# A change to a kernel

A Trainium2 kernel in raw Bass for eight cores. Each change is traced through the code before it is run; then its result is given, and at the end why.

## The inputs

From the reference program:

~~~python
kernel_name = 'mk_prb_d1_jaxref_1024_1404c6'
def setup_inputs(seed: int = 0):
    np.random.seed(seed)
    _w = jnp.asarray
    def _L0_attn_setup():
        import jax, jax.numpy as jnp
        import numpy as np
        D_MODEL = 1024
        N_HEADS = 16
        D_LATENT = 256
        HEAD_DIM = D_MODEL // N_HEADS
        def apply_rope(x):
            B, T, H, D = x.shape
            inv_freq = 1.0 / 10000.0 ** (jnp.arange(0, D, 2, dtype=jnp.float32) / D)
            t = jnp.arange(T, dtype=jnp.float32)
            freqs = t[:, None] * inv_freq[None, :]
            sin_f = jnp.sin(freqs)[None, :, None, :]
            cos_f = jnp.cos(freqs)[None, :, None, :]
            x1, x2 = jnp.split(x, 2, axis=-1)
            return jnp.concatenate([x1 * cos_f - x2 * sin_f, x1 * sin_f + x2 * cos_f], axis=-1)
        key = jax.random.key(seed)
        ks = jax.random.split(key, 10)
        B, T = (4, 4096)
        s = lambda fan_in: 1.0 / np.sqrt(fan_in)
        return {'x': jax.random.normal(ks[0], (B, T, D_MODEL), dtype=jnp.float32), 'Wq': jax.random.normal(ks[1], (D_MODEL, D_MODEL), dtype=jnp.float32) * s(D_MODEL), 'bq': jnp.zeros((D_MODEL,), jnp.float32), 'Wdown': jax.random.normal(ks[2], (D_MODEL, D_LATENT), dtype=jnp.float32) * s(D_MODEL), 'bdown': jnp.zeros((D_LATENT,), jnp.float32), 'Wup': jax.random.normal(ks[3], (D_LATENT, 2 * D_MODEL), dtype=jnp.float32) * s(D_LATENT), 'bup': jnp.zeros((2 * D_MODEL,), jnp.float32), 'Wout': jax.random.normal(ks[4], (D_MODEL, D_MODEL), dtype=jnp.float32) * s(D_MODEL), 'bout': jnp.zeros((D_MODEL,), jnp.float32)}
    _L0_attn_in = _L0_attn_setup()
    def _L0_ffn_setup():
        import jax, jax.numpy as jnp
        import numpy as np
        B, S, D, E = (2, 2048, 1024, 8)
        key = jax.random.key(seed)
        ks = jax.random.split(key, 5)
        x = jax.random.normal(ks[0], (B, S, D), dtype=jnp.float32)
        router_w = jax.random.normal(ks[1], (E, D), dtype=jnp.float32) * 0.02
        router_b = jnp.zeros((E,), dtype=jnp.float32)
        expert_w = jax.random.normal(ks[2], (E, D, D), dtype=jnp.float32) * 0.02
        expert_b = jnp.zeros((E, D), dtype=jnp.float32)
        return {'x': x, 'router_w': router_w, 'router_b': router_b, 'expert_w': expert_w, 'expert_b': expert_b}
    _L0_ffn_in = _L0_ffn_setup()
    _d = {
        "L0_attn_x": _L0_attn_in["x"],
        "L0_attn_Wq": _L0_attn_in["Wq"],
        "L0_attn_bq": _L0_attn_in["bq"],
        "L0_attn_Wdown": _L0_attn_in["Wdown"],
        "L0_attn_bdown": _L0_attn_in["bdown"],
        "L0_attn_Wup": _L0_attn_in["Wup"],
        "L0_attn_bup": _L0_attn_in["bup"],
        "L0_attn_Wout": _L0_attn_in["Wout"],
        "L0_attn_bout": _L0_attn_in["bout"],
        "L0_ffn_router_w": _L0_ffn_in["router_w"],
        "L0_ffn_router_b": _L0_ffn_in["router_b"],
        "L0_ffn_expert_w": _L0_ffn_in["expert_w"],
        "L0_ffn_expert_b": _L0_ffn_in["expert_b"],
    }
    _x0 = _d["L0_attn_x"]
    _d["L0_attn_x"] = jax.random.normal(jax.random.fold_in(jax.random.key(seed), 1), (8, 4096, 1024), dtype=_x0.dtype)
    del _x0
    return _d
~~~

## The kernel

This version passes the check below. Parts that the changes do not touch are left out, as marked.

~~~python
import numpy as np
import concourse.bass as bass
import concourse.mybir as mybir
from concourse.bass_utils import run_bass_kernel_spmd
F32 = mybir.dt.float32
BF16 = mybir.dt.bfloat16
I32 = mybir.dt.int32
AF = mybir.ActivationFunctionType
ALU = mybir.AluOpType
AX = mybir.AxisListType
NCORES = 8
T_ALL = 4096
TOK = 256
NT = T_ALL // TOK
NTILE = 39
EROWS = 4096
TABROWS = 8 * EROWS + 128
def build_core():
    nc = bass.Bass("TRN2", target_bir_lowering=False)
    def din(name, shape, dt=F32):
        return nc.dram_tensor(name, shape, dt, kind="ExternalInput").ap()
    x_d = din("x", [T_ALL, 1024])
# ... lines 23 to 33 left out
    out_d = nc.dram_tensor("out", [T_ALL + 256, 1024], F32, kind="ExternalOutput").ap()
    xs_d = nc.dram_tensor("xs", [T_ALL + 1, 1024], BF16).ap()
    tab_d = nc.dram_tensor("tab", [TABROWS, 2], I32).ap()
    EXP0 = 16512
    cur = [EXP0 + 8 * 16384]
    def at(name, shape, dt, offset):
        return nc.alloc_sbuf_tensor_at(name, shape, dt, offset=offset)
    def new(name, shape, dt):
        n = 1
        for s in shape[1:]:
            n *= s
        n *= 2 if dt == BF16 else 4
        o = cur[0]
        cur[0] += (n + 31) // 32 * 32
        assert cur[0] <= 229368, cur[0]
        return at(name, shape, dt, o)
    def hi(c):
        return EXP0 + 8192 * c + 4096
# ... lines 52 to 130 left out
    par39 = new("par39", [128, NTILE], F32)
    idf = new("idf", [128, NTILE], F32)
    gate = new("gate", [128, NTILE], F32)
    idxg = new("idxg", [128, NTILE], I32)
    idxs = new("idxs", [128, NTILE], I32)
# ... lines 136 to 148 left out
    NG = 6
# ... lines 150 to 153 left out
    mrow = new("mrow", [64, 256], I32)
    midf = at("midf", [64, 128], F32, M0 + 1280)
    mgf = at("mgf", [64, 128], F32, M0 + 1792)
    X2O = sf_off(nc, x2b[0])
    yb = [at("y%d" % b, [128, 1024], F32, X2O + 4096 * b) for b in range(4)]
# ... lines 159 to 161 left out
    with ExitStack() as st:
        e = st.enter_context
        ps = e(nc.psum_tensor("ps", [128, 4096], F32))
        ps_bf = ps[:].bitcast(BF16)
        def sem(n):
            return e(nc.semaphore(n))
# ... lines 168 to 212 left out
        a_ava = sem("a_ava")
        a_avb = sem("a_avb")
        a_apply = sem("a_apply")
        a_v = sem("a_v")
        a_rp = sem("a_rp")
        a_exp = sem("a_exp")
        a_vst = sem("a_vst")
        a_gexp = sem("a_gexp")
        a_gx = sem("a_gx")
        v_const = sem("v_const")
        v_rw = sem("v_rw")
        v_stats = sem("v_stats")
        v_negb = sem("v_negb")
        v_ght = sem("v_ght")
        v_q = sem("v_q")
        v_k = sem("v_k")
        v_xt = sem("v_xt")
        v_sub = sem("v_sub")
        v_pt = sem("v_pt")
        v_lg = sem("v_lg")
        v_oh = sem("v_oh")
        v_slot = sem("v_slot")
        v_op = sem("v_op")
        v_tab = sem("v_tab")
        v_meta = sem("v_meta")
        v_idx = sem("v_idx")
        v_y = sem("v_y")
        block = e(nc.Block())
        def re(a, pat, **kw):
            return a.rearrange(pat, **kw)
        def bank(b, n=512):
            return ps[:, 512 * b:512 * b + n]
        LG0 = 7 * 512 + 256
        RK0 = 7 * 512 + 272
        TOT0 = 7 * 512 + 288
        GT0 = 2 * 6 * 512
        GTL = 2 * 5 * 512
        XTB = [0, 4]
        RPB = [2, 6]
        def blocks(t):
            return re(t[:], "p (s c t) -> p s c t", s=7, c=8)
        @block.gpsimd
        def _(gpsimd):
            def iota(out, pat, base=0, cm=0):
                return gpsimd.iota(out, pat, base=base, channel_multiplier=cm,
                                   allow_small_or_imprecise_dtypes=True)
            def wload(dst, src, s):
                gpsimd.dma_start(out=dst, in_=src).then_inc(s, 16)
            iota(icol[:], [[0, 1]], cm=1)
            iota(irow[:], [[1, 128]])
            iota(c32[:], [[32, 4], [1, 8]])
            iota(jm[:], [[0, 4], [1, 2], [0, 16]])
            iota(je[:], [[-1, 2], [0, 16]], base=1)
            iota(w8[:], [[0, 2], [-1, 8]], base=8)
            iota(base[:], [[EROWS, 8]])
            iota(dif8[:], [[1, 8], [-1, 8]])
            iota(iota39[:], [[1, NTILE]])
            iota(i128[:], [[128, 32]])
            iota(pr8[:, 0:40], [[0, 20], [128, 2]])
            gpsimd.iota(re(meta[:], "p (c two) -> p c two", two=2)[:, :, 0],
                        [[128, 32]], base=0, channel_multiplier=1)
            fl = re(fill[:], "p (j two) -> p j two", two=2)
            gpsimd.memset(fill[:], 0)
            gpsimd.drain()
            gpsimd.iota(fl[:, :, 0], [[0, 2], [1, 128]], base=T_ALL,
                        channel_multiplier=0)
            gpsimd.drain().then_inc(g_const, 1)
            wload(wdn[:], wdn_d, d_wdn)
            for b in range(4):
                wload(wq[b][:], wq_d[b], d_wq[b])
            wload(wk[:], wk_d, d_wk)
            wload(wv[:], wv_d, d_wv)
            gpsimd.wait_ge(d_xv, 32)
            for r in range(2):
                wload(wo[:, 4096 * r:4096 * r + 4096], wo_d[r], d_wo)
            gpsimd.wait_ge(v_const, 1)
            wload(exb9[0:8, :], exb_d, d_exb)
            wload(exb9[8:9, :], bo_d, d_exb)
            def elo(c):
                wload(wx[c][:, 0:2048], exw_d[c][:, 0:2048], d_elo)
            def ehi(c):
                wload(wx[c][:, 2048:4096], exw_d[c][:, 2048:4096], d_ehi)
            def scatter(i):
                gpsimd.wait_ge(v_slot, i + 1)
                for g in range(2):
                    c = 2 * i + g
                    gpsimd.indirect_dma_start(
                        out=tab_d[:, :],
                        out_offset=bass.IndirectOffsetOnAxis(ap=sloti[:, c:c + 1], axis=0),
                        in_=meta[:, 2 * c:2 * c + 2], in_offset=None).then_inc(d_scat, 16)
            def gather(j):
                dst = xga[j] if j < 2 else xg[(j - 2) % NG]
                s = d_ga[j] if j < 2 else d_g[(j - 2) % NG]
                gpsimd.indirect_dma_start(
                    out=dst[:], out_offset=None, in_=xs_d[:, :],
                    in_offset=bass.IndirectOffsetOnAxis(ap=idxg[:, j:j + 1], axis=0),
                ).then_inc(s, 16)
# ... lines 310 to 359 left out
            for j in range(NTILE):
                if j >= 2 and j + NG < NTILE:
                    gpsimd.wait_ge(p_gx, j + 1)
                    gather(j + NG)
# ... lines 364 to 377 left out
        def _(vector):
# ... lines 379 to 411 left out
            def stats_half(i, g):
                if g == 0:
                    vector.wait_ge(d_x[i % 4], 32 * (i // 4 + 1))
                for s in range(2):
                    vector.bn_stats(out=stats[:, 12 * g + 6 * s:12 * g + 6 * s + 6],
                                    in_=xb[i % 4][g][:, 512 * s:512 * s + 512])
            def stats_aggr():
                vector.drain()
                for g in range(2):
                    vector.bn_aggr(out=mv[:, 2 * g:2 * g + 2],
                                   in_=stats[:, 12 * g:12 * g + 12])
                vector.drain().then_inc(v_stats, 1)
            def neg_mean(i):
                vector.wait_ge(a_rstd, i + 1)
                vector.scalar_tensor_tensor(
                    out=negb[:], in0=re(mv[:], "p (g two) -> p g two", two=2)[:, :, 0],
                    scalar=-1.0, in1=rinv[:], op0=ALU.mult,
                    op1=ALU.mult).then_inc(v_negb, 1)
            def xnt_evac(i):
                for g in range(2):
                    vector.wait_ge(p_xt, 2 * i + g + 1)
                    o = 1024 * (XTB[i == 1] + g)
                    vector.tensor_copy(
                        out=re(xnT[:], "p (k t) -> p k t", k=8)[:, :, 128 * g:128 * g + 128],
                        in_=re(ps_bf[:, o:o + 1024],
                               "p (k t) -> p k t", k=8)).then_inc(v_xt, 1)
            def routing1(i):
                l3 = re(lg[:], "p (g e) -> p g e", g=2)
                v3 = re(val[:], "p (g e) -> p g e", g=2)
                vector.wait_ge(p_lg, i + 1)
                tt(out=l3, in0=re(ps[:, LG0:LG0 + 16], "p (g e) -> p g e", g=2),
                   in1=rinv[:].unsqueeze(2).broadcast_to([128, 2, 8]), op=ALU.mult)
                vector.drain()
# ... lines 445 to 459 left out
                vector.drain().then_inc(v_oh, 1)
            def routing2(i):
                t3 = re(t1[:], "p (g e) -> p g e", g=2)
                o3 = re(oh[:], "p (g e) -> p g e", g=2)
                gate = re(meta_f, "p (c two) -> p c two", two=2)[:, 2 * i:2 * i + 2, 1]
                vector.wait_ge(p_rk, i + 1)
                tt(out=t3, in0=re(ps[:, RK0:RK0 + 16], "p (g e) -> p g e", g=2),
                   in1=base[:].unsqueeze(1).broadcast_to([128, 2, 8]), op=ALU.add)
                vector.wait_ge(a_gexp, i + 1)
                vector.tensor_reduce(out=den[:], in_=re(gex[:], "p (g e) -> p g e", g=2),
                                     axis=AX.X, op=ALU.add)
                vector.drain()
                tt(out=t3, in0=t3, in1=o3, op=ALU.mult)
                vector.reciprocal(out=gate, in_=den[:])
                tt(out=base[:], in0=base[:], in1=ps[:, TOT0:TOT0 + 8], op=ALU.add)
                vector.drain()
                vector.tensor_reduce(out=slotf[:], in_=t3, axis=AX.X, op=ALU.add)
                if i >= 3:
                    vector.wait_ge(p_gt, i - 2)
                tt(out=re(ghx[i % 3][:], "p (g c) -> p g c", g=2)[:, :, 0:8], in0=o3,
                   in1=gate.unsqueeze(2).broadcast_to([128, 2, 8]), op=ALU.mult)
                vector.drain()
                vector.tensor_copy(out=sloti[:, 2 * i:2 * i + 2], in_=slotf[:])
                vector.drain().then_inc(v_slot, 1)
            def proj_evac(b, dst, bias):
                d4 = re(blocks(dst)[:, 0:7:2, 2 * b:2 * b + 2, :], "p s c t -> p c s t")
                return tt(out=d4,
                          in0=re(bank(b), "p (c s t) -> p c s t", c=2, s=4),
                          in1=bias[:, 2 * b:2 * b + 2].unsqueeze(2).unsqueeze(3)
                          .broadcast_to([128, 2, 4, 64]), op=ALU.add)
            def sm1(i, h):
                s3 = re(bank(h), "p (o c) -> p o c", c=32)
                vector.wait_ge(p_s, 2 * i + h + 1)
                vector.tensor_reduce(out=mx16[h][:], in_=s3, axis=AX.X, op=ALU.max)
                vector.drain()
                if i == 0 and h == 0:
                    vector.wait_ge(d_tab, 32)
                if 2 * i + h >= 1:
                    vector.wait_ge(a_exp, 2 * i + h)
                tt(out=re(sf[:], "p (o c) -> p o c", c=32), in0=s3,
                   in1=mx16[h][:].unsqueeze(2).broadcast_to([128, 16, 32]),
                   op=ALU.subtract).then_inc(v_sub, 1)
            def sm2(i, h):
                p3 = re(pe[h][:], "p (o c) -> p o c", c=32)
                vector.wait_ge(a_exp, 2 * i + h + 1)
                vector.tensor_reduce(out=s16[:], in_=p3, axis=AX.X, op=ALU.add)
                vector.drain()
                vector.reciprocal(out=r16[:], in_=s16[:])
                vector.drain()
                tt(out=p3, in0=p3, in1=r16[:].unsqueeze(2).broadcast_to([128, 16, 32]),
                   op=ALU.mult)
                vector.drain()
                if i > 0:
                    vector.wait_ge(p_av, 2 * (i - 1) + h + 1)
                vector.transpose(out=pT[h][:], in_=pe[h][:]).then_inc(v_pt, 1)
            OPB = [[3, 2], [6, 4]]
            def op_evac(i, h, n):
                xs_ = xb[i % 4][h][:, 512 * n:512 * n + 512]
                ob = OPB[h][n] if i < NT - 1 else 2 * h + n
                vector.wait_ge(p_op, 4 * i + 2 * h + n + 1)
                tt(out=xs_, in0=bank(ob), in1=xs_, op=ALU.add).then_inc(v_op, 1)
            def tile_table():
                tm = re(tmpt[:, 0:256], "p (e m) -> p e m", e=8)
                vector.tensor_scalar(out=n8[:], in0=w8[:, 0:8], scalar1=-8.0,
                                     scalar2=float(EROWS), op0=ALU.add, op1=ALU.mult)
                vector.drain()
                tt(out=n8[:], in0=base[:], in1=n8[:], op=ALU.add)
                vector.drain()
                tt(out=tm, in0=n8[:].unsqueeze(2).broadcast_to([128, 8, 32]),
                   in1=i128[:].unsqueeze(1).broadcast_to([128, 8, 32]), op=ALU.is_gt)
                vector.drain()
                vector.tensor_reduce(out=tl8[:], in_=tm, axis=AX.X, op=ALU.add)
                vector.drain()
                vector.tensor_scalar(out=tl8[:], in0=tl8[:], scalar1=1.0, scalar2=None,
                                     op0=ALU.max)
                vector.drain()
                t8 = re(tmpt[:, 0:64], "p (e f) -> p e f", e=8)
                tt(out=t8, in0=tl8[:].unsqueeze(1).broadcast_to([128, 8, 8]),
                   in1=re(tri8[:], "p (e f) -> p e f", e=8), op=ALU.mult)
                vector.drain()
                vector.tensor_reduce(out=ce8[:], in_=t8, axis=AX.X, op=ALU.add)
                vector.drain()
                vector.tensor_scalar(out=gec[:], in0=ce8[:], scalar1=icol[:, 0:1],
                                     scalar2=None, op0=ALU.is_le)
                tj = re(tmpt[0:1, 0:8 * NTILE], "p (j e) -> p j e", e=8)
                tt(out=tj, in0=iota39[0:1, :].unsqueeze(2).broadcast_to([1, NTILE, 8]),
                   in1=ce8[0:1, :].unsqueeze(1).broadcast_to([1, NTILE, 8]), op=ALU.is_ge)
                vector.drain()
                vector.tensor_reduce(out=ejc[:], in_=gec[:], axis=AX.X, op=ALU.add)
                vector.tensor_reduce(out=ej[0:1, :], in_=tj, axis=AX.X, op=ALU.add)
                vector.drain()
                tt(out=gec[:], in0=gec[:], in1=tl8[:], op=ALU.mult)
                vector.tensor_scalar(out=tabi[0:1, 0:NTILE], in0=ej[0:1, :], scalar1=7.0,
                                     scalar2=512.0, op0=ALU.min, op1=ALU.mult)
                vector.drain()
                vector.tensor_reduce(out=csc[:], in_=gec[:], axis=AX.X, op=ALU.add)
                vector.drain()
                tt(out=csc[:], in0=icol[:], in1=csc[:], op=ALU.subtract)
                vector.drain()
                vector.scalar_tensor_tensor(out=csc[:], in0=ejc[:], scalar=32.0,
                                            in1=csc[:], op0=ALU.mult, op1=ALU.add)
                vector.drain()
                vector.tensor_scalar(out=rowi[:], in0=csc[:], scalar1=256.0, scalar2=None,
                                     op0=ALU.min)
                vector.drain().then_inc(v_tab, 1)
            def meta_rows():
                vector.wait_ge(d_meta, 16)
                mr = re(mrow[0:NTILE, :], "p (t two) -> p t two", two=2)
                mf = re(mrow_f[0:NTILE, :], "p (t two) -> p t two", two=2)
                vector.tensor_copy(out=midf[0:NTILE, :], in_=mr[:, :, 0])
                vector.tensor_copy(out=mgf[0:NTILE, :], in_=mf[:, :, 1])
                vector.drain().then_inc(v_meta, 1)
            def meta_cols():
                vector.wait_ge(p_meta, 1)
                vector.tensor_copy(out=idf[:], in_=ps[:, 1024:1024 + NTILE])
                vector.tensor_copy(out=gate[:], in_=ps[:, 1088:1088 + NTILE])
                vector.drain()
                vector.tensor_scalar(out=idxg[:], in0=idf[:], scalar1=float(T_ALL),
                                     scalar2=None, op0=ALU.min)
                vector.scalar_tensor_tensor(out=cs[:], in0=idf[:], scalar=float(T_ALL),
                                            in1=par39[:], op0=ALU.is_ge, op1=ALU.mult)
                vector.drain()
                tt(out=idxs[:], in0=idf[:], in1=cs[:], op=ALU.add)
                vector.drain().then_inc(v_idx, 1)
            def y_evac(j):
                vector.wait_ge(p_y, j + 1)
                if j == 0:
                    vector.wait_ge(d_o[2], 32 * 4)
                if j == 2:
                    vector.wait_ge(d_o[3], 32 * 4)
                if j >= 4:
                    vector.wait_ge(d_y[j % 4], 16 * (j // 4))
                vector.tensor_scalar(out=yb[j % 4][:], in0=bank(2 * (j % 3), 1024),
                                     scalar1=gate[:, j:j + 1], scalar2=None,
                                     op0=ALU.mult).then_inc(v_y, 1)
            stats_half(0, 0)
            stats_half(0, 1)
            stats_aggr()
            r3 = re(rT[:], "p (k e) -> p k e", k=8)[:, :, 0:8]
            vector.wait_ge(d_rw, 16)
            vector.tensor_reduce(out=rsum[:], in_=re(r3, "p k e -> p e k"),
                                 axis=AX.X, op=ALU.add).then_inc(v_rw, 1)
            neg_mean(0)
            vector.wait_ge(p_rw, 1)
            tt(out=r3, in0=r3, in1=ps[:, 1536:1544].unsqueeze(1).broadcast_to([128, 8, 8]),
               op=ALU.subtract).then_inc(v_rw, 1)
            xnt_evac(0)
            vector.wait_ge(d_small, 16)
            routing1(0)
            def ght_copy(i):
                vector.wait_ge(p_gt, i + 1)
                o = GT0 if i < NT - 1 else GTL
                vector.tensor_copy(out=ghT[0:32, :],
                                   in_=ps_bf[0:32, o:o + 256]).then_inc(v_ght, 1)
            def q_evacs(i):
                for b in range(4):
                    vector.wait_ge(p_q, 4 * i + b + 1)
                    proj_evac(b, qs, bq).then_inc(v_q, 1)
                    if b == 0 and i < NT - 1:
                        routing2(i)
            def k_evacs(i):
                for b in range(4):
                    vector.wait_ge(p_k, 4 * i + b + 1)
                    proj_evac(b, ks, bk).then_inc(v_k, 1)
            def stats_block(i):
                stats_half(i, 0)
                stats_half(i, 1)
                stats_aggr()
            q_evacs(0)
            k_evacs(0)
            sm1(0, 0)
            sm1(0, 1)
            stats_block(1)
            neg_mean(1)
            sm2(0, 0)
            sm2(0, 1)
            xnt_evac(1)
            routing1(1)
            stats_block(2)
            neg_mean(2)
            for i in range(1, NT - 1):
                ght_copy(i - 1)
                q_evacs(i)
                k_evacs(i)
                xnt_evac(i + 1)
                if i + 2 < NT:
                    stats_block(i + 2)
                op_evac(i - 1, 0, 0)
                routing1(i + 1)
                op_evac(i - 1, 0, 1)
                sm1(i, 0)
                sm1(i, 1)
                if i + 2 < NT:
                    neg_mean(i + 2)
                op_evac(i - 1, 1, 0)
                op_evac(i - 1, 1, 1)
                sm2(i, 0)
                sm2(i, 1)
            L = NT - 1
            routing2(L)
            tile_table()
            ght_copy(L - 1)
            q_evacs(L)
            k_evacs(L)
            meta_rows()
            op_evac(L - 1, 0, 0)
            meta_cols()
            op_evac(L - 1, 0, 1)
            sm1(L, 0)
            sm1(L, 1)
            sm2(L, 0)
            op_evac(L - 1, 1, 0)
            sm2(L, 1)
            op_evac(L - 1, 1, 1)
            ght_copy(L)
            y_evac(0)
            y_evac(1)
            for h in range(2):
                for n in range(2):
                    op_evac(L, h, n)
# ... lines 680 to 682 left out
        def _(scalar):
            def rstd(i):
                scalar.wait_ge(v_stats, i + 1)
                scalar.activation(out=lnv[:],
                                  in_=re(mv[:], "p (g two) -> p g two", two=2)[:, :, 1],
                                  func=AF.Ln, bias=epsc[:, 0:1])
                scalar.drain()
                if i > 0:
                    scalar.wait_ge(v_oh, i)
                scalar.activation(out=rinv[:], in_=lnv[:], func=AF.Exp,
                                  scale=-0.5).then_inc(a_rstd, 1)
            def apply(i):
                scalar.wait_ge(v_negb, i + 1)
                if i > 0:
                    scalar.wait_ge(p_xt, 2 * i)
                    scalar.wait_ge(d_xs, 16 * i)
                for g in range(2):
                    scalar.activation(out=xn[:, 1024 * g:1024 * g + 1024],
                                      in_=xb[i % 4][g][:],
                                      func=AF.Identity, scale=rinv[:, g:g + 1],
                                      bias=negb[:, g:g + 1]).then_inc(a_apply, 1)
            def rp_evac(i):
                scalar.wait_ge(p_rp, i + 1)
                if i > 0:
                    scalar.wait_ge(p_lg, i)
                scalar.copy(out=rp[:], in_=bank(RPB[i == 1], 256)).then_inc(a_rp, 1)
            def gate_exp(i):
                scalar.wait_ge(v_lg, i + 1)
                if i > 0:
                    scalar.wait_ge(v_slot, i)
                scalar.activation(out=gex[:], in_=lg[:], func=AF.Exp).then_inc(a_gexp, 1)
            def gx_evac(j):
                scalar.wait_ge(p_gx, j + 1)
                if j >= 2:
                    scalar.wait_ge(p_y, j - 1)
                b = 6 + j % 2
                scalar.copy(out=xgT[j % 2][:], in_=ps_bf[:, 1024 * b:1024 * b + 1024]
                            ).then_inc(a_gx, 1)
            def av_evac(i, h, s):
                scalar.wait_ge(p_av, 2 * i + h + 1)
                if i > 0:
                    scalar.wait_ge(p_op, 4 * (i - 1) + 2 * h + 2)
                for hl in range(2):
                    ins = scalar.copy(
                        out=re(oT[h][64 * hl:64 * hl + 64, :], "p (c j t) -> p c j t",
                               c=8, j=2),
                        in_=re(ps[64 * hl:64 * hl + 64, 2048:4096],
                               "p (t j l c) -> p l c j t", j=2, l=2, c=8)[:, hl])
                ins.then_inc(s, 1)
# ... lines 732 to 743 left out
            def lat_evac(i):
                scalar.wait_ge(p_lat, i + 1)
                if i > 0:
                    scalar.wait_ge(p_v, 2 * i)
                for m in range(2):
                    ins = scalar.activation(out=lat[:, 256 * m:256 * m + 256],
                                            in_=ps[:, 2560 + 256 * m:2816 + 256 * m],
                                            func=AF.Identity, bias=bdn[:, m:m + 1])
                ins.then_inc(a_lat, 1)
            def vs_evac(i):
                for r in range(2):
                    scalar.wait_ge(p_v, 2 * i + r + 1)
                    if i > 0 and r == 0:
                        scalar.wait_ge(p_vt, 2 * i)
                    for c in range(4 * r, 4 * r + 4):
                        ins = scalar.activation(
                            out=blocks(vs)[:, 0:7:2, c, :],
                            in_=re(ps[:, 2048 + 256 * c:2304 + 256 * c],
                                   "p (s t) -> p s t", s=4),
                            func=AF.Identity, bias=bvf[:, c:c + 1])
                    ins.then_inc(a_v, 1)
            def exp_half(i, h):
                scalar.wait_ge(v_sub, 2 * i + h + 1)
                if i > 0:
                    scalar.wait_ge(v_pt, 2 * (i - 1) + h + 1)
                scalar.activation(out=pe[h][:], in_=sf[:], func=AF.Exp,
                                  scale=0.125).then_inc(a_exp, 1)
            def vst_half(i, h):
                scalar.wait_ge(p_vt, 2 * i + h + 1)
                if i > 0:
                    scalar.wait_ge(p_av, 2 * (i - 1) + h + 1)
                scalar.copy(out=re(vst[h][:], "p (o l d) -> p o l d", l=2, d=64),
                            in_=re(ps_bf[:, 1024 * (2 + h):1024 * (3 + h)],
                                   "p (o d) -> p o d", d=64).unsqueeze(2)
                            .broadcast_to([128, 16, 2, 64])).then_inc(a_vst, 1)
# ... lines 779 to 813 left out
        def _(tensor):
            mm = tensor.matmul
            def xnt(i):
                for g in range(2):
                    tensor.wait_ge(a_apply, 2 * i + g + 1)
                    for k in range(8):
                        o = 1024 * (XTB[i == 1] + g) + 128 * k
                        ins = tensor.transpose(
                            out=ps_bf[:, o:o + 128],
                            in_=xn[:, 1024 * g + 128 * k:1024 * g + 128 * k + 128],
                            identity=idbf[:])
                    ins.then_inc(p_xt, 1)
            def router(i):
                if i == 0:
                    tensor.wait_ge(d_xt0, 32)
                else:
                    tensor.wait_ge(d_xt, 32 * i)
                for r in range(2):
                    for c in range(4):
                        k = 4 * r + c
                        o = 512 * RPB[i == 1]
                        ins = mm(out=ps[32 * c:32 * c + 32, o:o + 256],
                                 lhsT=rT[:, 32 * k:32 * k + 32],
                                 rhs=xT[r][:, 256 * c:256 * c + 256],
                                 start=(r == 0), stop=(r == 1), tile_position=(0, 32 * c))
                ins.then_inc(p_rp, 1)
            def logits(i):
                tensor.wait_ge(a_rp, i + 1)
                for g in range(2):
                    ins = mm(out=ps[:, LG0 + 8 * g:LG0 + 8 * g + 8],
                             lhsT=rp[:, 128 * g:128 * g + 128], rhs=sel[:],
                             start=True, stop=True)
                ins.then_inc(p_lg, 1)
            def ranks(i):
                tensor.wait_ge(v_oh, i + 1)
                mm(out=ps[:, RK0:RK0 + 8], lhsT=utri[:], rhs=oh[:, 0:8],
                   start=True, stop=True)
                mm(out=ps[:, RK0 + 8:RK0 + 16], lhsT=utri[:], rhs=oh[:, 8:16],
                   start=True, stop=False)
                mm(out=ps[:, RK0 + 8:RK0 + 16], lhsT=onesb[:], rhs=oh[:, 0:8],
                   start=False, stop=True)
                mm(out=ps[:, TOT0:TOT0 + 8], lhsT=onesb[:], rhs=oh[:, 0:8],
                   start=True, stop=False)
                mm(out=ps[:, TOT0:TOT0 + 8], lhsT=onesb[:], rhs=oh[:, 8:16],
                   start=False, stop=True).then_inc(p_rk, 1)
            def av(i, h, part):
                for o in range(4 * part, 4 * part + 4):
                    for a in range(4):
                        c0 = 512 * (4 + a) + 32 * o
                        ins = mm(out=ps[:, c0:c0 + 32],
                                 lhsT=vst[h][32 * a:32 * a + 32, 128 * o:128 * o + 128],
                                 rhs=pT[h][32 * a:32 * a + 32, 32 * o:32 * o + 32],
                                 start=True, stop=True, tile_position=(32 * a, 0))
                if part == 3:
                    ins.then_inc(p_av, 1)
            def pair(t, h, tk):
                c0 = 1536 * h + tk
                return t[64 * h:64 * h + 64, c0:c0 + 31 * 64 + 1:64]
            OPB = [[3, 2], [6, 4]]
            def outproj(i, h, n, lo, hi_):
                ob = bank(OPB[h][n] if i < NT - 1 else 2 * h + n)
                for k in range(lo, hi_):
                    if k == 0:
                        mm(out=ob, lhsT=ghT[:, 128 * h:128 * h + 128],
                           rhs=exb9[:, 512 * n:512 * n + 512], start=True, stop=False)
                    else:
                        w0 = 1024 * (k - 1) + 512 * n
                        ins = mm(out=ob, lhsT=oT[h][:, 128 * k - 128:128 * k],
                                 rhs=wo[:, w0:w0 + 512], start=False, stop=(k == 8))
                if hi_ == 9:
                    ins.then_inc(p_op, 1)
            def scores(i, h, part):
                for o in range(8 * part, 8 * part + 8):
                    for a in range(4):
                        tk = 16 * a + o
                        ins = mm(out=ps[32 * a:32 * a + 32, 512 * h + 32 * o:512 * h + 32 * o + 32],
                                 lhsT=pair(qs, h, tk), rhs=pair(ks, h, tk),
                                 start=False, stop=(o == 15), skip_group_check=True,
                                 tile_position=(64 * h, 32 * a))
                if part == 1:
                    ins.then_inc(p_s, 1)
            def vtrans(i, h, part):
                for o in range(8 * part, 8 * part + 8):
                    for a in range(4):
                        tk = 16 * a + o
                        ins = tensor.transpose(
                            out=ps_bf[32 * a:32 * a + 32,
                                      1024 * (2 + h) + 64 * o:1024 * (2 + h) + 64 * o + 64],
                            in_=pair(vs, h, tk),
                            identity=idbf[64 * h:64 * h + 64, 64 * h:64 * h + 64],
                            tile_position=(64 * h, 32 * a))
                if part == 1:
                    ins.then_inc(p_vt, 1)
            def gx(j):
                if j < 2:
                    tensor.wait_ge(d_ga[j], 16)
                else:
# ... lines 911 to 919 left out
            wreg = [tensor.alloc_register("woff%d" % q) for q in range(4)]
            def expert_tile(j):
                if j % 4 == 0:
                    tensor.reg_load(wreg, tabi[0:1, j:j + 4])
                tensor.wait_ge(a_gx, j + 1)
                if j == 4:
                    tensor.wait_ge(d_ehi, 16 * 16)
                wof = tensor.snap(wreg[j % 4], min_val=0, max_val=7 * 512)
                for n in range(2):
                    for k in range(8):
                        ins = mm(out=bank(2 * (j % 3) + n),
                                 lhsT=xgT[j % 2][:, 128 * k:128 * k + 128],
                                 rhs=wx[8 * n + k][:, bass.ds(wof, 512)],
                                 start=(k == 0), stop=(k == 7))
                        release(tensor, [wof * 2 + (EXP0 + 8192 * (8 * n + k))])
                ins.then_inc(p_y, 1)
                release(tensor, [wof * 2, wof])
            tensor.wait_ge(v_const, 2)
            tensor.wait_ge(v_rw, 1)
            mm(out=ps[:, 1536:1544], lhsT=onesf[:], rhs=rsum[:], start=True,
               stop=True).then_inc(p_rw, 1)
            xnt(0)
            tensor.wait_ge(v_rw, 2)
            router(0)
            logits(0)
            for i in range(NT):
                tensor.wait_ge(v_xt, 2 * (i + 1))
                if i == 0:
                    tensor.wait_ge(d_wdn, 16)
                if i >= 2:
                    tensor.wait_ge(a_avb, i - 1)
                for m in range(2):
                    for k in range(8):
                        ins = mm(out=ps[:, 2560 + 256 * m:2816 + 256 * m],
                                 lhsT=wdn[:, 256 * k + 128 * m:256 * k + 128 * m + 128],
                                 rhs=xnT[:, 256 * k:256 * k + 256],
                                 start=(k == 0), stop=(k == 7))
                ins.then_inc(p_lat, 1)
                if i > 0:
                    tensor.wait_ge(v_slot, i)
                    if i >= 2:
                        tensor.wait_ge(v_op, 4 * (i - 2) + 3)
                    for g in range(2):
                        ins = tensor.transpose(out=ps_bf[0:32, GT0 + 128 * g:GT0 + 128 * g + 128],
                                               in_=ghx[(i - 1) % 3][:, 32 * g:32 * g + 32],
                                               identity=idbf[:])
                    ins.then_inc(p_gt, 1)
                if i == 0:
                    tensor.wait_ge(a_rp, 1)
                for b in range(4):
                    if i == 0:
                        tensor.wait_ge(d_wq[b], 16)
                    elif b < 2:
                        tensor.wait_ge(v_sub, 2 * (i - 1) + b + 1)
                    else:
                        tensor.wait_ge(a_vst, 2 * (i - 1) + b - 1)
                    for c in range(2):
                        for k in range(8):
                            ins = mm(out=ps[:, 512 * b + 256 * c:512 * b + 256 * c + 256],
                                     lhsT=wq[b][:, 256 * k + 128 * c:256 * k + 128 * c + 128],
                                     rhs=xnT[:, 256 * k:256 * k + 256],
                                     start=(k == 0), stop=(k == 7))
                        if c == 1:
                            ins.then_inc(p_q, 1)
                        if b == 0 and c == 0 and i < NT - 1:
                            ranks(i)
                        if i > 0 and b >= 2:
                            if b == 2 and c == 0:
                                tensor.wait_ge(v_pt, 2 * (i - 1) + 1)
                                tensor.wait_ge(a_vst, 2 * (i - 1) + 1)
                                tensor.wait_ge(v_ght, i)
                                if i >= 2:
                                    tensor.wait_ge(v_op, 4 * (i - 1))
                                tensor.wait_ge(v_slot, i + 1)
                                tensor.wait_ge(a_lat, i + 1)
                            av(i - 1, 0, 2 * (b - 2) + c)
                tensor.wait_ge(a_lat, i + 1)
                if i == 0:
                    tensor.wait_ge(d_wk, 16)
                for b in range(4):
                    tensor.wait_ge(v_q, 4 * i + b + 1)
                    for c in range(2):
                        m = 2 * b + c
                        for k in range(2):
                            ins = mm(out=ps[:, 512 * b + 256 * c:512 * b + 256 * c + 256],
                                     lhsT=wk[:, 1024 * k + 128 * m:1024 * k + 128 * m + 128],
                                     rhs=lat[:, 256 * k:256 * k + 256],
                                     start=(k == 0), stop=(k == 1))
                    ins.then_inc(p_k, 1)
                if i == 0:
                    tensor.wait_ge(d_wv, 16)
                    tensor.wait_ge(v_slot, 1)
                else:
                    tensor.wait_ge(a_ava, i)
                for b in range(4):
                    for c in range(2):
                        m = 2 * b + c
                        for k in range(2):
                            o = 512 * (4 + b) + 256 * c
                            ins = mm(out=ps[:, o:o + 256],
                                     lhsT=wv[:, 1024 * k + 128 * m:1024 * k + 128 * m + 128],
                                     rhs=lat[:, 256 * k:256 * k + 256],
                                     start=(k == 0), stop=(k == 1))
                    if b % 2 == 1:
                        ins.then_inc(p_v, 1)
                if i > 0 and i + 1 < NT:
                    tensor.wait_ge(v_k, 4 * i + 3)
                    xnt(i + 1)
                    router(i + 1)
                if i > 0:
                    tensor.wait_ge(v_k, 4 * (i + 1))
                    tensor.wait_ge(a_ava, i)
                    if i == 1:
                        tensor.wait_ge(d_wo, 32)
                        tensor.wait_ge(d_exb, 32)
                    outproj(i - 1, 0, 0, 0, 3)
                    tensor.wait_ge(a_v, 2 * (i + 1))
                    tensor.wait_ge(v_pt, 2 * i)
                    tensor.wait_ge(a_vst, 2 * i)
                    for q in range(4):
                        av(i - 1, 1, q)
                        if q < 3:
                            outproj(i - 1, 0, 0, 3 + 2 * q, 5 + 2 * q)
                tensor.wait_ge(v_k, 4 * (i + 1))
                if i == NT - 1:
                    tensor.wait_ge(v_meta, 1)
                    tensor.transpose(out=ps[:, 1024:1024 + NTILE], in_=midf[0:NTILE, :],
                                     identity=id32[0:NTILE, 0:NTILE])
                    tensor.transpose(out=ps[:, 1088:1088 + NTILE], in_=mgf[0:NTILE, :],
                                     identity=id32[0:NTILE, 0:NTILE]).then_inc(p_meta, 1)
                if i > 0 and i + 1 < NT:
                    tensor.wait_ge(v_xt, 2 * (i + 2))
                for h in range(2):
                    mm(out=bank(h), lhsT=umat[:],
                       rhs=emat[:].unsqueeze(1).broadcast_to([128, 16, 32]),
                       start=True, stop=False, skip_group_check=True)
                tensor.wait_ge(d_xq, 32 * (i + 1))
                tensor.wait_ge(d_xk, 32 * (i + 1))
                scores(i, 0, 0)
                if i > 0 and i + 1 < NT:
                    tensor.wait_ge(a_rp, i + 2)
                if i == NT - 1:
                    tensor.wait_ge(v_idx, 1)
                if i > 0:
                    outproj(i - 1, 0, 1, 0, 4)
                scores(i, 0, 1)
                if i > 0:
                    outproj(i - 1, 0, 1, 4, 9)
                scores(i, 1, 0)
                if i > 0:
                    tensor.wait_ge(a_avb, i)
                else:
                    tensor.wait_ge(a_v, 2)
                if i > 0 and i + 1 < NT:
                    logits(i + 1)
                if i > 0:
                    outproj(i - 1, 1, 0, 0, 3)
                scores(i, 1, 1)
                if i > 0:
                    outproj(i - 1, 1, 0, 3, 6)
                    tensor.wait_ge(v_op, 4 * (i - 1) + 2)
                tensor.wait_ge(d_xv, 32 * (i + 1))
                vtrans(i, 0, 0)
                if i > 0:
                    outproj(i - 1, 1, 0, 6, 9)
                vtrans(i, 0, 1)
                if i > 0:
                    outproj(i - 1, 1, 1, 0, 4)
                vtrans(i, 1, 0)
                if i > 0:
                    outproj(i - 1, 1, 1, 4, 9)
                vtrans(i, 1, 1)
                if i == NT - 2:
                    ranks(NT - 1)
                if i == 0:
                    tensor.wait_ge(a_v, 2)
                    xnt(1)
                    router(1)
                    logits(1)
            L = NT - 1
            tensor.wait_ge(v_op, 4 * L)
            gx(0)
            gx(1)
            for g in range(2):
                ins = tensor.transpose(out=ps_bf[0:32, GTL + 128 * g:GTL + 128 * g + 128],
                                       in_=ghx[L % 3][:, 32 * g:32 * g + 32],
                                       identity=idbf[:])
            ins.then_inc(p_gt, 1)
            tensor.wait_ge(d_elo, 16 * 16)
            tensor.wait_ge(v_sub, 2 * NT)
            expert_tile(0)
            tensor.wait_ge(a_gx, 2)
            tensor.wait_ge(v_pt, 2 * L + 1)
            tensor.wait_ge(a_vst, 2 * L + 1)
            tensor.wait_ge(v_ght, NT)
            for q in range(4):
                av(L, 0, q)
            tensor.wait_ge(a_vst, 2 * NT)
            expert_tile(1)
            tensor.wait_ge(v_pt, 2 * NT)
            tensor.wait_ge(a_ava, NT)
            for q in range(4):
                av(L, 1, q)
            tensor.wait_ge(v_y, 1)
            outproj(L, 0, 0, 0, 9)
            outproj(L, 0, 1, 0, 9)
            tensor.wait_ge(a_avb, NT)
# ... lines 1127 to 1130 left out
            for j in range(2, NTILE):
                if j + 1 < NTILE:
                    gx(j + 1)
                if j == 3:
                    tensor.wait_ge(v_op, 4 * NT - 2)
                if j == 4:
                    tensor.wait_ge(v_op, 4 * NT)
                if j >= 5:
                    tensor.wait_ge(v_y, j - 2)
                expert_tile(j)
        @block.sync
        def _(sync):
            def dma(dst, src, s, slow=False):
                sync.dma_start(out=dst, in_=src,
                               allow_slow_non_contiguous=slow).then_inc(s, 16)
            def xload(i):
                for g in range(2):
                    r0 = TOK * i + 128 * g
                    dma(xb[i % 4][g][:], x_d[r0:r0 + 128, :], d_x[i % 4])
            def xtload(i):
                sync.wait_ge(p_rp, i)
                for r in range(2):
                    dma(xT[r][:], xT_d[i][:, 1024 * r:1024 * r + 1024], d_xt)
            def xsstore(i):
                sync.wait_ge(a_apply, 2 * (i + 1))
                dma(re(xs_d[TOK * i:TOK * (i + 1), :], "(g p) n -> p g n", p=128),
                    re(xn[:], "p (g n) -> p g n", g=2), d_xs)
            def swap(t, s):
                v = re(t[:], "p (s n) -> p s n", s=7)
                dma(v[0:64, 1:4:2], v[64:128, 0:3:2], s)
                dma(v[64:128, 3:6:2], v[0:64, 4:7:2], s)
            def ostore(i, h):
                sync.wait_ge(v_op, 4 * i + 2 * h + 2)
                dma(out_d[TOK * i + 128 * h:TOK * i + 128 * h + 128, :],
                    xb[i % 4][h][:], d_o[i % 4])
# ... lines 1166 to 1175 left out
            for i in range(NT):
                sync.wait_ge(v_q, 4 * (i + 1))
                swap(qs, d_xq)
                sync.wait_ge(v_k, 4 * (i + 1))
                swap(ks, d_xk)
                sync.wait_ge(a_v, 2 * (i + 1))
# ... lines 1182 to 1201 left out
def release(engine, values):
    for v in values:
        engine.free_register(engine.get_value_cache().lower(v))
def sf_off(nc, t):
    return t.manual_sbuf_range[0]
# ... lines 1207 to 1213 left out
    def rows(w):
        k = w.shape[0] // 128
        return c_(w.reshape(k, 128, -1).transpose(1, 0, 2).reshape(128, -1))
# ... lines 1217 to 1246 left out
~~~

## The check

Each version is built for the chip and then run in the instruction-level simulator with its race detector on. The run must end, and the outputs must be finite and agree with the reference within bounds. A version can fail by a data race, a semaphore race, a deadlock, NaN or inf, wrong values, a read of memory that it has not written, or a refusal by the build. The simulator fills memory that was never written with NaN and refuses most reads of bytes that still belong to an earlier tile.

## Change 1, to the kernel above

~~~diff
--- before.py
+++ after.py
@@ -248,7 +248,7 @@
         GT0 = 2 * 6 * 512
         GTL = 2 * 5 * 512
         XTB = [0, 4]
-        RPB = [2, 6]
+        RPB = [3, 6]
         def blocks(t):
             return re(t[:], "p (s c t) -> p s c t", s=7, c=8)
         @block.gpsimd
@@ -512,7 +512,7 @@
                 if i > 0:
                     vector.wait_ge(p_av, 2 * (i - 1) + h + 1)
                 vector.transpose(out=pT[h][:], in_=pe[h][:]).then_inc(v_pt, 1)
-            OPB = [[3, 2], [6, 4]]
+            OPB = [[2, 3], [6, 4]]
             def op_evac(i, h, n):
                 xs_ = xb[i % 4][h][:, 512 * n:512 * n + 512]
                 ob = OPB[h][n] if i < NT - 1 else 2 * h + n
@@ -571,8 +571,8 @@
                 vector.drain().then_inc(v_meta, 1)
             def meta_cols():
                 vector.wait_ge(p_meta, 1)
-                vector.tensor_copy(out=idf[:], in_=ps[:, 1024:1024 + NTILE])
-                vector.tensor_copy(out=gate[:], in_=ps[:, 1088:1088 + NTILE])
+                vector.tensor_copy(out=idf[:], in_=ps[:, 1536:1536 + NTILE])
+                vector.tensor_copy(out=gate[:], in_=ps[:, 1600:1600 + NTILE])
                 vector.drain()
                 vector.tensor_scalar(out=idxg[:], in0=idf[:], scalar1=float(T_ALL),
                                      scalar2=None, op0=ALU.min)
@@ -615,8 +615,8 @@
                 for b in range(4):
                     vector.wait_ge(p_q, 4 * i + b + 1)
                     proj_evac(b, qs, bq).then_inc(v_q, 1)
-                    if b == 0 and i < NT - 1:
-                        routing2(i)
+                    if i == 0 and b == 0:
+                        routing2(0)
             def k_evacs(i):
                 for b in range(4):
                     vector.wait_ge(p_k, 4 * i + b + 1)
@@ -638,6 +638,7 @@
             stats_block(2)
             neg_mean(2)
             for i in range(1, NT - 1):
+                routing2(i)
                 ght_copy(i - 1)
                 q_evacs(i)
                 k_evacs(i)
@@ -869,7 +870,7 @@
             def pair(t, h, tk):
                 c0 = 1536 * h + tk
                 return t[64 * h:64 * h + 64, c0:c0 + 31 * 64 + 1:64]
-            OPB = [[3, 2], [6, 4]]
+            OPB = [[2, 3], [6, 4]]
             def outproj(i, h, n, lo, hi_):
                 ob = bank(OPB[h][n] if i < NT - 1 else 2 * h + n)
                 for k in range(lo, hi_):
@@ -955,6 +956,8 @@
                                  rhs=xnT[:, 256 * k:256 * k + 256],
                                  start=(k == 0), stop=(k == 7))
                 ins.then_inc(p_lat, 1)
+                if 0 < i < NT - 1:
+                    ranks(i)
                 if i > 0:
                     tensor.wait_ge(v_slot, i)
                     if i >= 2:
@@ -981,8 +984,8 @@
                                      start=(k == 0), stop=(k == 7))
                         if c == 1:
                             ins.then_inc(p_q, 1)
-                        if b == 0 and c == 0 and i < NT - 1:
-                            ranks(i)
+                        if i == 0 and b == 0 and c == 0:
+                            ranks(0)
                         if i > 0 and b >= 2:
                             if b == 2 and c == 0:
                                 tensor.wait_ge(v_pt, 2 * (i - 1) + 1)
@@ -1025,6 +1028,7 @@
                 if i > 0 and i + 1 < NT:
                     tensor.wait_ge(v_k, 4 * i + 3)
                     xnt(i + 1)
+                    tensor.wait_ge(v_k, 4 * (i + 1))
                     router(i + 1)
                 if i > 0:
                     tensor.wait_ge(v_k, 4 * (i + 1))
@@ -1043,9 +1047,9 @@
                 tensor.wait_ge(v_k, 4 * (i + 1))
                 if i == NT - 1:
                     tensor.wait_ge(v_meta, 1)
-                    tensor.transpose(out=ps[:, 1024:1024 + NTILE], in_=midf[0:NTILE, :],
+                    tensor.transpose(out=ps[:, 1536:1536 + NTILE], in_=midf[0:NTILE, :],
                                      identity=id32[0:NTILE, 0:NTILE])
-                    tensor.transpose(out=ps[:, 1088:1088 + NTILE], in_=mgf[0:NTILE, :],
+                    tensor.transpose(out=ps[:, 1600:1600 + NTILE], in_=mgf[0:NTILE, :],
                                      identity=id32[0:NTILE, 0:NTILE]).then_inc(p_meta, 1)
                 if i > 0 and i + 1 < NT:
                     tensor.wait_ge(v_xt, 2 * (i + 2))
@@ -1077,7 +1081,7 @@
                 scores(i, 1, 1)
                 if i > 0:
                     outproj(i - 1, 1, 0, 3, 6)
-                    tensor.wait_ge(v_op, 4 * (i - 1) + 2)
+                    tensor.wait_ge(v_op, 4 * (i - 1) + 1)
                 tensor.wait_ge(d_xv, 32 * (i + 1))
                 vtrans(i, 0, 0)
                 if i > 0:
@@ -1085,6 +1089,7 @@
                 vtrans(i, 0, 1)
                 if i > 0:
                     outproj(i - 1, 1, 1, 0, 4)
+                    tensor.wait_ge(v_op, 4 * (i - 1) + 2)
                 vtrans(i, 1, 0)
                 if i > 0:
                     outproj(i - 1, 1, 1, 4, 9)
~~~

### Trace

1. The hunks, in diff order:
- `RPB` becomes `[3, 6]`: the router output and `rp_evac` move from bank 2 to bank 3, except for i = 1.
- `OPB` becomes `[[2, 3], [6, 4]]` on the vector engine: banks of the two h = 0 output halves swap.
- `meta_cols` reads 1536 and 1600 (bank 3) instead of 1024 and 1088 (bank 2).
- `q_evacs` calls `routing2` only for i = 0; the vector loop calls `routing2(i)` before `ght_copy(i - 1)`.
- `OPB` on the tensor engine matches.
- `ranks(i)` for 0 < i < NT-1 moves to just after the latent matmuls; `ranks(0)` stays.
- A new `v_k` wait of 4(i+1) precedes `router(i + 1)`.
- Meta transposes write 1536 and 1600.
- The wait before `vtrans(i, 0, 0)` falls to 4(i-1)+1; a wait of 4(i-1)+2 is added before `vtrans(i, 1, 0)`.

2. Can `router(0)` in bank 3 hit the weight-sum matmul, which writes `ps[:, 1536:1544]`? The vector engine subtracts from that region with `.then_inc(v_rw, 1)`, its second increment. The tensor engine runs `tensor.wait_ge(v_rw, 2)` before `router(0)`, so the read is over. The next writer of bank 3 is Q at i = 0, b = 3, and `tensor.wait_ge(a_rp, 1)` stands before that whole loop.

3. Is bank 3 free for `router(i + 1)` on a middle trip, i = 5? Q and K fill banks 0 to 3, and K's bank 3 is read by the fourth `proj_evac`, which brings `v_k` to 24. The old wait, 4*5+3 = 23, would leave that read open. The added wait is 4*(5+1) = 24, exactly the fourth evacuation. `xnt(6)` before it writes banks 0 and 1, whose evacuations are covered by 23. The added wait cannot close a cycle: all four K matmul groups are issued earlier, and `k_evacs` waits only for `p_k`.

4. Does `outproj(4, 0, 0)` now meet the router evacuation? It writes bank 2 while ScalarE may be copying bank 3. The Trainium skill's PSUM page describes collisions within one bank and quadrant, and different banks run clean, so this overlap is safe. Bank 2 was released by `v_k` of 24. Next, `outproj(4, 0, 1)` writes bank 3 with start at k = 0; before it stands `tensor.wait_ge(a_rp, i + 2)`, here 7, which is `rp_evac(6)`. The old reader is finished.

5. Is the weaker wait before `vtrans(i, 0, 0)` enough? `vtrans` for h writes `1024 * (2 + h)` in bf16 columns, bank 2 + h. Bank 2 holds output half (0,0); its `op_evac` is the first of four, so at i = 5 `v_op` is 17 after it, and the wait is 4*4+1 = 17. Bank 3 holds half (0,1), evacuated at 18; the new wait before `vtrans(i, 1, 0)` is 4*4+2 = 18. At i = 0 neither bank holds an output half, and K was awaited through `v_k` of 4. Each half is thus matched to its own bank. The vector engine reaches 18 through `routing1(6)`, which needs `logits(6)`; that is issued before both waits, so no cycle arises.

6. On the next trip Q writes bank 2 and 3 at b = 2 and 3. The waits are `a_vst` of 2(i-1)+1 and 2(i-1)+2, the `vst_half` reads of banks 2 and 3 respectively. They are unaffected by the swap.

7. Last trip, i = 15: `outproj(14, 0, 0)` goes to bank 2, because 14 < NT-1, and the meta transposes go to bank 3 after `v_k` of 64. No router runs then, since i + 1 = NT. `op_evac(14, 0, 0)` reads bank 2 and `meta_cols` reads bank 3 at the moved columns 1536 to 1574 and 1600 to 1638, the same ones written. Then `outproj(14, 0, 1)` overwrites bank 3 only after `tensor.wait_ge(v_idx, 1)`, which is raised after both copies. `meta_rows` and the first output evacuation have their producers issued before those transposes.

8. Moved `ranks(i)`: does it write bank 7 too early? It loses the `v_sub` wait of the Q loop that used to stand before it. Its own `v_oh` of i+1 means `routing1(i)` has read the logits and written `oh`. The ScalarE readers of bank 7 are `av_evac` of earlier trips and `vs_evac`. For i >= 2, `a_avb` of i-1 is awaited before the latent matmuls; for i = 1, `a_v` of 2 was awaited before `logits(1)`. The earlier V evacuation is covered by `a_v` of 2i on the previous trip, before its second `av`. Nothing else on ScalarE reads bank 7 at that point in the printed lines.

9. Is `routing2(i)`'s read of bank 7 protected from later writers? After `ranks(i)` come transposes to bank 6, Q in banks 0 to 3, then `av(i - 1, 0, ...)` in banks 4 to 7. Before the first `av` stands `tensor.wait_ge(v_slot, i + 1)`, and that increment follows the final drain of `routing2(i)`. The `start` clears in `ranks` run as closed groups, one after another, with no other group open in bank 7.

10. Does the reorder on the vector engine deadlock? At i = 1 it waits for `p_rk` of 2: `ranks(1)` needs `v_oh` of 2 and `v_xt` of 4, both raised before the loop. At i = 5 the same come from trip 4. It then waits for `a_gexp` of i+1; `gate_exp(i)` needs `v_lg` of i+1 and `v_slot` of i, both already given. The scalar main order is left out. None of the printed scalar helpers waits for `v_q`, `p_q` or `v_ght`, which are what the move delays. At i >= 3 the `p_gt` wait of i-2 belongs to trip i-2. `ght_copy(i - 1)` needs `p_gt` of i, whose `v_slot` of i is earlier.

11. Counts: `routing2` runs once for 0, for 1 to 14 in the loop, and for 15 at `routing2(L)`; `ranks` runs for 0, for 1 to 14, and for 15 at the end of i = 14. Both total 16, so later `v_slot` and `p_rk` thresholds still hold. `oh` is rewritten only by `routing1(i+1)`, after `routing2(i)` saw `p_rk`. `gex` is rewritten after `v_slot` of i+1. `ghx[i % 3]` keeps its `p_gt` guard.

12. Tail: `expert_tile(1)` uses banks 2 and 3, after `v_op` of 60 and `a_vst` of 32; outputs of trip 15 still use banks 0 to 3 by the unchanged `2 * h + n`.

13. No fault stands. The riskiest new access is `router(i + 1)` into bank 3 against the fourth K evacuation, closed by `tensor.wait_ge(v_k, 4 * (i + 1))`; the next is `vtrans(i, 1, 0)`, closed by the added `v_op` wait. What remains open is the unseen scalar order. The forecast is a pass.

Verdict before the run: it passes the check (chance of passing: 91 in 100).

### Result

The version passed the check. It also gave the right result on a Trainium2 chip.

## Why change 1 passed

A near version failed with a data race:

~~~text
PsumBankConflict: PSUM bank conflict (core 0): PE WRITE(ps) and the earlier DVE READ(ps) both use PSUM bank 3, partitions 0-31, and nothing orders them: the earlier instruction is DVE instruction #107 and engine PE is only synchronized with DVE instructions through #106.
Prior Instruction I-812 : DVE TensorTensor out=[dt.bfloat16@ks_90_set+384:[[3584, 128], [64, 2], [1024, 4], [1, 64]]] in=[dt.float32@ps_set+1536:[[4096, 128], [1, 512]], dt.float32@sml_sb_106_set+14:[[34, 128], [1, 2], [0, 4], [0, 64]]] op=AluOpType.add  update:S[v_k]++1
[cut]
~~~

From that version to this one:

~~~diff
--- before.py
+++ after.py
@@ -1029,4 +1029,5 @@
                     tensor.wait_ge(v_k, 4 * i + 3)
                     xnt(i + 1)
+                    tensor.wait_ge(v_k, 4 * (i + 1))
                     router(i + 1)
                 if i > 0:
~~~

The riskiest place is `router(i + 1)`. With `RPB = [3, 6]` it writes bank 3 on trips 1 to 14 (on trip 0, `router(1)` writes bank 6), after K fills banks 0 to 3. The older `tensor.wait_ge(v_k, 4 * i + 3)` covers only three of the trip's four evacuations. That is enough for `xnt(i + 1)` in banks 0 and 1, but not for bank 3, which the fourth `proj_evac` reads. The added `tensor.wait_ge(v_k, 4 * (i + 1))` waits for that one.

The near version lacks only this line. Its message names a DVE add that reads `ps_set+1536`, bank 3, writes `ks_90_set+384` and updates `v_k`: the evacuation with b = 3. PE is synchronised one DVE instruction short, #106 against #107. The PE writer is not printed by name; partitions 0-31 fit the first column tile of `router`, so it is likely that matmul.

The rule comes from the message, and the PSUM page agrees: a TensorE write and a VectorE read in one bank and quadrant must be ordered. Before the change the router used bank 2, whose evacuation is the third, so 4 * i + 3 sufficed.

The swapped output banks hold through the `v_op` waits of 4 * (i - 1) + 1 and + 2. The near version on a chip: not run.

The trace in hindsight. The forecast was right. Step 3 decided it: at i = 5 the old wait reaches 23 and the fourth evacuation makes `v_k` 24, the same one-short gap that the near version's message reports as #106 against #107. Step 10 rested partly on left-out lines, the scalar engine's main order and the place where `v_lg` is raised; step 8 took from the partly printed `routing1` that the logits are read and `oh` is written before `v_oh`. The result settles the open doubt of step 13 for this version: the unseen scalar order makes no deadlock with the earlier `routing2(i)`, and the moved `ranks(i)` drew no race report. The chip run also gave right values.

To carry over. When a matmul output moves to another PSUM bank, recount the semaphore wait before it against the evacuation that reads the new bank; a count that covered the third bank is one short for the fourth.
